# A change to a kernel

A Trainium2 kernel in raw Bass for eight cores. Each change is traced through the code before it is run; then its result is given, and at the end why.

## The inputs

From the reference program:

~~~python
kernel_name = 'mk_seq_preln_d1_jaxref_4096_1f4364'
def setup_inputs(seed: int = 0):
    np.random.seed(seed)
    _w = jnp.asarray
    def _L0_attn_setup():
        import jax, jax.numpy as jnp
        import numpy as np
        BLOCK_H = 32
        BLOCK_W = 32
        N_FEAT = 4096
        K_FEAT = 4096
        key = jax.random.key(seed)
        k1, k2, k3 = jax.random.split(key, 3)
        data = jax.random.normal(k1, (4, 1024, K_FEAT), dtype=jnp.float32)
        weight = jax.random.normal(k2, (N_FEAT, K_FEAT), dtype=jnp.float32) * 0.02
        nb, kb = (N_FEAT // BLOCK_H, K_FEAT // BLOCK_W)
        block_pattern = jax.random.randint(k3, (nb, kb), 0, 2, dtype=jnp.int32)
        mask = jnp.repeat(jnp.repeat(block_pattern, BLOCK_H, axis=0), BLOCK_W, axis=1)
        return {'data': data, 'weight': weight, 'mask': mask}
    _L0_attn_in = _L0_attn_setup()
    def _L0_ffn_setup():
        import jax, jax.numpy as jnp
        import numpy as np
        R = 16
        NUM_EXPERTS = 8
        TOP_K = 2
        LORA_ALPHA = 32
        SCALING = LORA_ALPHA / R
        key = jax.random.key(seed)
        ks = jax.random.split(key, 6)
        d_in, d_out = (4096, 4096)
        x = jax.random.normal(ks[0], (4, 2048, d_in), dtype=jnp.float32)
        W_base = jax.random.normal(ks[1], (d_out, d_in), dtype=jnp.float32) * 0.02
        b_base = jax.random.normal(ks[2], (d_out,), dtype=jnp.float32) * 0.02
        W_router = jax.random.normal(ks[3], (NUM_EXPERTS, d_in), dtype=jnp.float32) * 0.01
        A = jax.random.normal(ks[4], (NUM_EXPERTS, R, d_in), dtype=jnp.float32) * 0.02
        B = jax.random.normal(ks[5], (NUM_EXPERTS, d_out, R), dtype=jnp.float32) * 0.02
        return {'x': x, 'W_base': W_base, 'b_base': b_base, 'W_router': W_router, 'A': A, 'B': B}
    _L0_ffn_in = _L0_ffn_setup()
    _d = {
        "L0_attn_data": _L0_attn_in["data"],
        "L0_attn_weight": _L0_attn_in["weight"],
        "L0_attn_mask": _L0_attn_in["mask"],
        "L0_ffn_W_base": _L0_ffn_in["W_base"],
        "L0_ffn_b_base": _L0_ffn_in["b_base"],
        "L0_ffn_W_router": _L0_ffn_in["W_router"],
        "L0_ffn_A": _L0_ffn_in["A"],
        "L0_ffn_B": _L0_ffn_in["B"],
    }
    _x0 = _d["L0_attn_data"]
    _d["L0_attn_data"] = jax.random.normal(jax.random.fold_in(jax.random.key(seed), 1), (2, 4096, 4096), dtype=_x0.dtype)
    del _x0
    return _d
~~~

## The kernel

This version passes the check below. Lines that stand in the diff are not repeated here, as marked.

~~~python
import numpy as np
import ml_dtypes
import concourse.bass as bass
import concourse.mybir as mybir
from concourse.bass_utils import run_bass_kernel_spmd
F32 = mybir.dt.float32
BF16 = mybir.dt.bfloat16
I32 = mybir.dt.int32
AF = mybir.ActivationFunctionType
ALU = mybir.AluOpType
AX = mybir.AxisListType
D = 4096
NT = 32
T = 1024
TC = T + 2
PC = 342
N_CORES = 8
# ... lines 18 to 24 stand in the diff
    w1_in = nc.dram_tensor("w1_in", [NT, 128, D], F32, kind="ExternalInput").ap()
    mk_in = nc.dram_tensor("mk_in", [NT, 128, D], I32, kind="ExternalInput").ap()
    w2_in = nc.dram_tensor("w2_in", [NT, 128, D], F32, kind="ExternalInput").ap()
    a_in = nc.dram_tensor("a_in", [128, D], F32, kind="ExternalInput").ap()
    b_in = nc.dram_tensor("b_in", [128, D], F32, kind="ExternalInput").ap()
    cst_in = nc.dram_tensor("cst_in", [128, 580], F32, kind="ExternalInput").ap()
    yt_out = nc.dram_tensor("yt_out", [NT, 128, T], F32, kind="ExternalOutput").ap()
    from contextlib import ExitStack
    with ExitStack() as ctx:
        e = ctx.enter_context
        X = e(nc.sbuf_tensor([128, NT, TC], BF16))
        X1 = e(nc.sbuf_tensor([128, NT, TC], BF16))
        W = e(nc.sbuf_tensor([128, NWB, D], BF16))
        MK = e(nc.sbuf_tensor([128, 2, D], BF16))
        ms = e(nc.sbuf_tensor([128, 2, 128], BF16))
        mb = e(nc.sbuf_tensor([128, 2, 128], BF16))
        rbc = e(nc.sbuf_tensor([128, TC], F32))
        nbc = e(nc.sbuf_tensor([128, TC], F32))
        tt_ = e(nc.sbuf_tensor([128, TC], F32))
        uu_ = e(nc.sbuf_tensor([128, TC], F32))
        sq = e(nc.sbuf_tensor([128, 2, T], BF16))
        cst = e(nc.sbuf_tensor([128, 580], F32))
        wrs = e(nc.sbuf_tensor([128, NT, 32], BF16))
        onesb = e(nc.sbuf_tensor([128, 128], BF16))
        onesf = e(nc.sbuf_tensor([128, 128], F32))
        idb = e(nc.sbuf_tensor([128, 128], BF16))
        bdb = e(nc.sbuf_tensor([128, 128], BF16))
        pickb = e(nc.sbuf_tensor([128, 16], BF16))
        q32 = e(nc.sbuf_tensor([128, 16], F32))
        qr = e(nc.sbuf_tensor([128, 16], F32))
        q3 = e(nc.sbuf_tensor([128, 48], BF16))
        r3b = e(nc.sbuf_tensor([128, 128], BF16))
        eps = e(nc.sbuf_tensor([128, 1], F32))
        wsum = e(nc.sbuf_tensor([128, 8], F32))
        crb = e(nc.sbuf_tensor([128, 8], F32))
        ltok = e(nc.sbuf_tensor([128, 80], F32))
        tok = e(nc.sbuf_tensor([128, 64], F32))
        rt = e(nc.sbuf_tensor([128, 10, 64], F32))
        psl = [e(nc.psum_tensor(f"pslot{i}", [128, 1536], F32)) for i in range(2)]
        pS = e(nc.psum_tensor("pstat", [128, 512], F32))
        pM = e(nc.psum_tensor("pmisc", [128, 512], F32))
        x1flat = X1[:].rearrange("p a c -> p (a c)")
        xflat = X[:].rearrange("p a c -> p (a c)")
# ... lines 68 to 73 stand in the diff
        bp = xflat[:, 8192:8192 + D]
        hw = xflat[:, 12288:12288 + TC]
        cexp = xflat[:, 13824:13824 + T]
        yst = [xflat[:, 16384 + 2048 * i:16384 + 2048 * (i + 1)].bitcast(F32) for i in range(NST)]
        mean_t = tok[:, 0:8]
        rstd_t = q32[:, 8:16]
        nmean_t = q32[:, 0:8]
        var_t = tok[:, 24:32]
        sd_t = tok[:, 32:40]
        m2_t = tok[:, 40:48]
        mx_t = tok[:, 48:56]
        sc_t = tok[:, 56:64]
        sWr = e(nc.semaphore("bias_and_router_weights_landed"))
        sCst = e(nc.semaphore("consts_landed"))
# ... lines 88 to 94 stand in the diff
        sRed = e(nc.semaphore("mask_tile_summed"))
        sBd = e(nc.semaphore("mask_blocks_summed"))
        sMk = e(nc.semaphore("weight_tile_masked"))
        sMq = e(nc.semaphore("weight_quarter_masked"))
        sSq = e(nc.semaphore("x_squares_ready"))
        sS1 = e(nc.semaphore("x_stats_matmuls_done"))
        sSc = e(nc.semaphore("stats_copied"))
        sLt = e(nc.semaphore("stats_turned"))
        sVr = e(nc.semaphore("variance_ready"))
        sSd = e(nc.semaphore("deviation_ready"))
        sSp = e(nc.semaphore("factors_split"))
        sFl = e(nc.semaphore("factors_flipped"))
        sRt = e(nc.semaphore("factor_rows_ready"))
        sBc = e(nc.semaphore("broadcast_matmuls_done"))
        sCa = e(nc.semaphore("broadcast_copied"))
        sP = e(nc.semaphore("first_product_tile_done"))
        sEv = e(nc.semaphore("first_product_psum_free"))
        sX1 = e(nc.semaphore("x1_tile_ready"))
        sQ1 = e(nc.semaphore("x1_squares_ready"))
        sS2 = e(nc.semaphore("x1_stats_matmuls_done"))
        sA = e(nc.semaphore("lora_a_done"))
        sAe = e(nc.semaphore("lora_a_psum_free"))
        sDf = e(nc.semaphore("router_difference_ready"))
        sEx = e(nc.semaphore("router_exp_ready"))
        sCx = e(nc.semaphore("combine_spread"))
        sCm = e(nc.semaphore("combine_turned"))
        sHw = e(nc.semaphore("lora_hw_ready"))
        sF = e(nc.semaphore("second_product_tile_done"))
        sFe = e(nc.semaphore("second_product_psum_free"))
        sY = e(nc.semaphore("out_tile_ready"))
        sSt = [e(nc.semaphore(f"out_slot{i}_stored")) for i in range(NST)]
        def piece(slot, c):
            return psl[slot][:, 512 * c:512 * c + PC]
        def pieces3(slot):
            return psl[slot][:].rearrange("p (b c) -> p b c", c=512)[:, :, 0:PC]
        def as3(ap):
            return ap.rearrange("p (b c) -> p b c", c=PC)
# ... lines 132 to 141 stand in the diff
                y.dma_start(yt_out[n], yst[n % NST][:, 0:T]).then_inc(sSt[n % NST], 16)
            last = NT - 1
            for i, (lo, hi) in enumerate(((684, 1024), (0, 342), (342, 684))):
                y.wait_ge(sY, last + 1 + i)
                y.dma_start(yt_out[last][:, lo:hi], yst[last % NST][:, lo:hi]).then_inc(sSt[last % NST], 16)
            for i in range(NST):
                y.wait_ge(sSt[i], 16 * (NT // NST + (2 if i == last % NST else 0)))
# ... lines 149 to 156 stand in the diff
                g.dma_start(W[:, n % NWB, :], w1_in[n], max_dma_last_dim=8192).then_inc(sW[n % NWB], 16)
# ... lines 158 to 180 stand in the diff
                i = NT + 1 + n
                if i - NWB < NT:
                    g.wait_ge(sP, i - NWB + 1)
                elif i - NWB == NT:
                    g.wait_ge(sA, 1)
                else:
                    g.wait_ge(sF, i - NWB - NT)
                g.dma_start(W[:, i % NWB, :], w2_in[n], max_dma_last_dim=8192).then_inc(sW[i % NWB], 16)
                if n == 2:
                    g.wait_ge(sP, NT)
                    g.dma_start(bp, b_in, max_dma_last_dim=8192).then_inc(sBp, 16)
        def prog_scalar(a):
            for kt in range(NT):
                a.wait_ge(sX[kt // 2], 16)
                if kt >= 2:
                    a.wait_ge(sS1, kt - 1)
# ... lines 197 to 220 stand in the diff
            a.wait_ge(sDf, 1)
            a.activation(rt[:, 5, :], rt[:, 4, :], AF.Exp).then_inc(sEx, 1)
            copy_factors(1)
        def prog_vector(v):
            dv = 0
            def own(ins):
                nonlocal dv
# ... lines 228 to 262 stand in the diff
                                mb[:, n % 2, :].rearrange("p (k j) -> p k j", j=4).unsqueeze(2)
                                .broadcast_to([128, NT, 32, 4]),
                                op=ALU.mult).then_inc(sMk, 1)
            def variance(r):
# ... lines 267 to 273 stand in the diff
                v.tensor_tensor(var_t, lt3[:, :, 9], m2_t, op=ALU.subtract).then_inc(sVr, 1)
            def factors(r):
                v.wait_ge(sSd, r + 1)
                own(v.reciprocal(rstd_t, sd_t))
                own(v.tensor_single_scalar(nmean_t, mean_t, -1.0, op=ALU.mult))
                own(v.tensor_copy(q3[:, 0:16], q32[:]))
                own(v.tensor_tensor(qr[:], q32[:], q3[:, 0:16], op=ALU.subtract))
                own(v.tensor_copy(q3[:, 16:32], qr[:]))
                own(v.tensor_tensor(qr[:], qr[:], q3[:, 16:32], op=ALU.subtract))
# ... lines 283 to 298 stand in the diff
            v.memset(onesb[:], 1.0)
            v.memset(wrs[:], 1.0)
# ... lines 301 to 308 stand in the diff
            v.tensor_copy(pickb[:], pick)
# ... lines 310 to 345 stand in the diff
            def r3(i):
                return rt[:, i, :].rearrange("p (t c) -> p t c", c=8)
            def over_e(ap):
                return ap.unsqueeze(2).broadcast_to([128, 8, 8])
            own(v.tensor_tensor(r3(0), crb[:].unsqueeze(1).broadcast_to([128, 8, 8]), over_e(mean_t), op=ALU.mult))
            own(v.tensor_tensor(r3(1), lt3[:, :, 0:8], r3(0), op=ALU.subtract))
            own(v.tensor_tensor(r3(2), r3(1), over_e(rstd_t), op=ALU.mult))
            own(v.tensor_reduce(mx_t, r3(2), axis=AX.X, op=ALU.max))
            v.tensor_tensor(r3(4), r3(2), over_e(mx_t), op=ALU.subtract).then_inc(sDf, 1)
            own(v.tensor_tensor(r3(3), r3(2), over_e(mx_t), op=ALU.is_equal))
            own(v.scalar_tensor_tensor(rt[:, 6, :], rt[:, 3, :], -1e30, rt[:, 2, :], op0=ALU.mult, op1=ALU.add))
            own(v.tensor_reduce(m2_t, r3(6), axis=AX.X, op=ALU.max))
            own(v.tensor_tensor(r3(7), r3(6), over_e(m2_t), op=ALU.is_equal))
            own(v.tensor_tensor(r3(8), r3(3), r3(7), op=ALU.add))
            factor_rows(1)
            v.wait_ge(sEx, 1)
            own(v.tensor_tensor(r3(9), r3(5), r3(8), op=ALU.mult))
            own(v.tensor_reduce(sc_t, r3(9), axis=AX.X, op=ALU.add))
            own(v.reciprocal(var_t, sc_t))
            own(v.scalar_tensor_tensor(sc_t, var_t, 2.0, sd_t, op0=ALU.mult, op1=ALU.mult))
            own(v.tensor_tensor(r3(0), r3(9), over_e(sc_t), op=ALU.mult))
            v.tensor_copy(cexp.rearrange("p (t c r) -> p t c r", c=8, r=16),
                          r3(0).unsqueeze(3).broadcast_to([128, 8, 8, 16])).then_inc(sCx, 1)
            v.wait_ge(sA, 1)
            v.wait_ge(sCa, 8)
            v.scalar_tensor_tensor(as3(tt_[:]), as3(nbc[:]), colsum(0), pieces3(0),
                                   op0=ALU.mult, op1=ALU.add).then_inc(sAe, 1)
            v.wait_ge(sAe, 1)
            own(v.tensor_tensor(uu_[:, 0:T], tt_[:, 0:T], rbc[:, 0:T], op=ALU.mult))
            v.memset(hw[:, T:TC], 0.0)
            v.wait_ge(sCm, 1)
            v.tensor_tensor(hw[:, 0:512], uu_[:, 0:512], pS[:], op=ALU.mult)
            v.tensor_tensor(hw[:, 512:T], uu_[:, 512:T], pM[:], op=ALU.mult).then_inc(sHw, 1)
            for n in range(NT - 1):
                slot = (n + 1) % 2
                v.wait_ge(sF, n + 1)
                if n >= 1:
                    v.wait_ge(sY, n)
                else:
                    v.wait_ge(sHw, 1)
                v.scalar_tensor_tensor(as3(tt_[:]), as3(nbc[:]), colsum(slot), pieces3(slot),
                                       op0=ALU.mult, op1=ALU.add).then_inc(sFe, 1)
                v.wait_ge(sFe, n + 1)
                own(v.tensor_tensor(uu_[:, 0:T], tt_[:, 0:T], rbc[:, 0:T], op=ALU.mult))
                if n >= NST:
                    v.wait_ge(sSt[n % NST], 16 * (n // NST))
                v.scalar_tensor_tensor(yst[n % NST][:, 0:T], uu_[:, 0:T], bias[:, n:n + 1], X1[:, n, 0:T],
                                       op0=ALU.add, op1=ALU.add).then_inc(sY, 1)
            n = NT - 1
            slot = (n + 1) % 2
            v.wait_ge(sSt[n % NST], 16 * (n // NST))
            v.wait_ge(sF, NT)
            v.wait_ge(sY, n)
            for i, (c, lo, hi) in enumerate(((2, 684, 1024), (0, 0, 342), (1, 342, 684))):
                v.wait_ge(sF, NT + i)
                if i == 0:
                    own(v.tensor_copy(qr[:, 0:1], colsum(slot)))
                own(v.scalar_tensor_tensor(tt_[:, lo:hi], nbc[:, lo:hi], qr[:, 0:1], piece(slot, c)[:, 0:hi - lo],
                                           op0=ALU.mult, op1=ALU.add))
                own(v.tensor_tensor(uu_[:, lo:hi], tt_[:, lo:hi], rbc[:, lo:hi], op=ALU.mult))
                v.scalar_tensor_tensor(yst[n % NST][:, lo:hi], uu_[:, lo:hi], bias[:, n:n + 1], X1[:, n, lo:hi],
                                       op0=ALU.add, op1=ALU.add).then_inc(sY, 1)
        def prog_tensor(t):
            def lhs(i, kt):
                return W[:, i % NWB, 128 * kt:128 * (kt + 1)]
            def mm3(slot, i, kt, src, start, stop):
                for c in range(3):
# ... lines 413 to 440 stand in the diff
                                   start=(b == 0), stop=(b == 3), skip_group_check=True)
# ... lines 442 to 449 stand in the diff
                for h, bank in ((0, pS), (1, pM)):
                    if s == 1:
                        t.wait_ge(sCa, 4 * r + h + 1)
                    for b in range(4):
                        i = 8 * s + 4 * h + b
                        ins = t.matmul(bank[:, 128 * b:128 * (b + 1)], pickb[0:48, i:i + 1].broadcast_to([48, 128]),
                                       r3b[0:48, :], start=(b == 0), stop=(b == 3), skip_group_check=True)
                    ins.then_inc(sBc, 1)
# ... lines 458 to 519 stand in the diff
            for n in range(NT):
                i = NT + 1 + n
                slot = (n + 1) % 2
                t.wait_ge(sW[i % NWB], w_landed(i))
                if n == 0:
                    t.wait_ge(sEv, NT)
                elif n == 1:
                    t.wait_ge(sAe, 1)
                    t.wait_ge(sCx, 1)
                    t.wait_ge(sCa, 8)
                    for tt in range(8):
                        bank = pS if tt < 4 else pM
                        ins = t.matmul(bank[:, 128 * (tt % 4):128 * (tt % 4 + 1)], cexp[:, 128 * tt:128 * (tt + 1)],
                                       idb[:], start=(tt % 4 == 0), stop=(tt % 4 == 3), skip_group_check=True)
                    ins.then_inc(sCm, 1)
                else:
                    t.wait_ge(sFe, n - 1)
                def lora_b(m, c):
                    return t.matmul(piece((m + 1) % 2, c), bp[:, 128 * m:128 * (m + 1)],
                                    hw[:, PC * c:PC * (c + 1)], start=False, stop=True, skip_group_check=True)
                if n < NT - 1:
                    for kt in range(NT):
                        mm3(slot, i, kt, X1, kt == 0, False)
                        if n == 0 and kt == 3:
                            flip(1)
                        if n == 0 and kt == 8:
                            broadcast(1, 0)
                        if n == 0 and kt == 13:
                            broadcast(1, 1)
                        if n == 1 and kt == 20:
                            t.wait_ge(sBp, 16)
                            t.wait_ge(sHw, 1)
                            for c in range(3):
                                ins = lora_b(0, c)
                            ins.then_inc(sF, 1)
                    if n >= 1:
                        for c in range(3):
                            ins = lora_b(n, c)
                        ins.then_inc(sF, 1)
                else:
                    for c in (2, 0, 1):
                        for kt in range(NT):
                            t.matmul(piece(slot, c), lhs(i, kt), X1[:, kt, PC * c:PC * (c + 1)],
                                     start=(kt == 0), stop=False, skip_group_check=True)
                        lora_b(n, c).then_inc(sF, 1)
        with nc.Block() as blk:
            @blk.gpsimd
            def _(g):
                prog_pool(g)
            @blk.sync
            def _(s):
                prog_sync(s)
            @blk.vector
            def _(v):
                prog_vector(v)
            @blk.scalar
            def _(a):
                prog_scalar(a)
            @blk.tensor
            def _(t):
                prog_tensor(t)
    return nc
def _turn_features(m):
    return m.reshape(NT, 4, 32, -1).transpose(0, 2, 1, 3).reshape(D, -1)
def _lay_square(w):
    wt = _turn_features(_turn_features(w).T)
    return np.ascontiguousarray(
        wt.reshape(NT, 128, NT, 128).transpose(2, 1, 0, 3)).reshape(NT, 128, D)
# ... lines 588 to 594 stand in the diff
    bd = (p[:, None] % 4 == p[None, :] % 4).astype(np.float32)
    sel = np.zeros((128, 2, 10), dtype=np.float32)
    for h in range(2):
        for c in range(8):
            sel[32 * h + c, h, c] = 1.0
        sel[32 * h + 8, h, 8] = 1.0 / D
        sel[64 + 32 * h + 8, h, 9] = 1.0 / D
    pick = np.zeros((128, 16), dtype=np.float32)
    for k in range(48):
        pick[k, k % 16] = 1.0
    return bd, idf, sel.reshape(128, 20), pick
def kernel(L0_attn_data, L0_attn_weight, L0_attn_mask, L0_ffn_W_base,
           L0_ffn_b_base, L0_ffn_W_router, L0_ffn_A, L0_ffn_B):
    x2d = np.asarray(L0_attn_data, dtype=np.float32).reshape(8192, D)
    consts = _consts()
    a_t = _turn_features(np.asarray(L0_ffn_A, dtype=np.float32).reshape(128, D).T)
    b_t = _turn_features(np.asarray(L0_ffn_B, dtype=np.float32).transpose(1, 0, 2).reshape(D, 128))
    r_t = _turn_features(np.asarray(L0_ffn_W_router, dtype=np.float32).T)
    bias = _turn_features(np.asarray(L0_ffn_b_base, dtype=np.float32).reshape(D, 1))
    shared = dict(
        w1_in=_lay_square(np.asarray(L0_attn_weight, dtype=np.float32)),
        mk_in=_lay_mask(np.asarray(L0_attn_mask, dtype=np.int32)),
        w2_in=_lay_square(np.asarray(L0_ffn_W_base, dtype=np.float32)),
        a_in=np.ascontiguousarray(a_t.reshape(NT, 128, 128).transpose(1, 0, 2)).reshape(128, D),
        b_in=np.ascontiguousarray(b_t.T),
        cst_in=np.concatenate(consts + (bias.reshape(NT, 128).T,
                                        r_t.reshape(NT, 128, 8).transpose(1, 0, 2).reshape(128, NT * 8)), axis=1))
    nc = build_core_program()
    in_maps = []
    for c in range(N_CORES):
        m = dict(shared)
        m["xt_in"] = np.ascontiguousarray(_turn_features(x2d[T * c:T * (c + 1), :].T)).reshape(NT, 128, T)
        in_maps.append(m)
    res = run_bass_kernel_spmd(nc, in_maps, core_ids=list(range(N_CORES)))
    out = np.empty((N_CORES * T, D), dtype=np.float32)
    for c, r in enumerate(res.results):
        yt = np.asarray(r["yt_out"]).reshape(NT, 32, 4, T).transpose(0, 2, 1, 3).reshape(D, T)
        out[T * c:T * (c + 1)] = yt.T
    return out.reshape(2, 4096, 4096)
~~~

## The check

Each version is built for the chip and then run in the instruction-level simulator with its race detector on. The run must end, and the outputs must be finite and agree with the reference within bounds. A version can fail by a data race, a semaphore race, a deadlock, NaN or inf, wrong values, a read of memory that it has not written, or a refusal by the build. The simulator fills memory that was never written with NaN and refuses most reads of bytes that still belong to an earlier tile.

## Change 1, to the kernel above

~~~diff
--- before.py
+++ after.py
@@ -18,7 +18,12 @@
 NWB = 4
 NXC = 16
 NST = 4
-NXM = 12
+NXA = 6
+NQ = 8
+ORDER = [2, 3, 4, 5, 0, 6, 1] + list(range(7, NT))
+MASK_PARTS = ((2, 0, 1), (2, 1, 2), (2, 2, 4), (3, 0, 2), (3, 2, 4), (4, 0, 2), (4, 2, 4))
+PART_AT = {(2, 4): 1, (2, 13): 2, (2, 28): 3, (3, 10): 4, (3, 27): 5, (4, 6): 6}
+STATS_AT = {5: 0, 7: 2, 9: 4, 11: 6, 12: 8, **{n: n - 3 for n in range(13, NT, 2)}}
 def build_core_program():
     nc = bass.Bass("TRN2", target_bir_lowering=False, dynamic_dma_scratch_size=16384)
     xt_in = nc.dram_tensor("xt_in", [NT, 128, T], F32, kind="ExternalInput").ap()
@@ -68,6 +73,7 @@
         ln2f = xflat[:, 0:8192].bitcast(F32)
         ln1f = x1flat[:, 16 * TC:16 * TC + 1024].bitcast(F32)
         ssb = [ln1f[:, 0:512], ln2f[:, 0:512]]
+        raw = [x1flat[:, (17 + 2 * i) * TC:(19 + 2 * i) * TC].bitcast(F32) for i in range(2)]
         bdf, idf = cst[:, 0:128], cst[:, 128:256]
         sel, pick = cst[:, 256:276], cst[:, 276:292]
         bias, wr32 = cst[:, 292:324], cst[:, 324:580]
@@ -88,7 +94,8 @@
         sX = [e(nc.semaphore(f"x_chunk{c}_landed")) for c in range(NXC)]
         sM = [e(nc.semaphore(f"mask_slot{i}_landed")) for i in range(2)]
         sW = [e(nc.semaphore(f"weight_slot{i}_landed")) for i in range(NWB)]
-        sWq = [[e(nc.semaphore(f"weight_tile{n}_quarter{q}_landed")) for q in range(4)] for n in (1, 2)]
+        sMp = {(n, q): e(nc.semaphore(f"mask_tile{n}_part{q}_landed")) for n, q, _ in MASK_PARTS}
+        sWq = [[e(nc.semaphore(f"weight_tile{n}_quarter{q}_landed")) for q in range(4)] for n in range(1, NQ + 1)]
         sBp = e(nc.semaphore("lora_b_landed"))
         sIni = e(nc.semaphore("vector_constants_ready"))
         sDv = e(nc.semaphore("vector_own_chain"))
@@ -132,10 +139,14 @@
         def colsum(slot):
             return psl[slot][:, 1024 + 340:1024 + 341]
         def w_landed(i):
-            return 16 * (i // NWB + (0 if i % NWB in (1, 2) else 1))
+            return 16 * (i // NWB - 1 if i > NQ else 1)
+        def m_landed(n):
+            return 16 * (n // 2 + 1 if n < 2 else n // 2 - 1 if n % 2 == 0 else n // 2)
+        def parts_summed(n):
+            return {0: 1, 1: 2, 2: 5, 3: 7, 4: 9}[n] if n < 5 else n + 5
         def prog_sync(y):
             y.dma_start(cst[:, 0:292], cst_in[:, 0:292]).then_inc(sCst, 16)
-            y.wait_ge(sMq, 5)
+            y.wait_ge(sMq, 9)
             y.dma_start(cst[:, 292:580], cst_in[:, 292:580]).then_inc(sWr, 16)
             for n in range(NT - 1):
                 y.wait_ge(sY, n + 1)
@@ -149,8 +160,12 @@
         def prog_pool(g):
             def load_mask(n):
                 if n >= 2:
-                    g.wait_ge(sRed, n - 1)
+                    g.wait_ge(sRed, parts_summed(n - 2))
                 g.dma_start(MK[:, n % 2, :], mk_in[n], max_dma_last_dim=8192).then_inc(sM[n % 2], 16)
+            def load_mask_part(n, q0, q1):
+                g.wait_ge(sRed, parts_summed(n - 2))
+                cols = slice(1024 * q0, 1024 * q1)
+                g.dma_start(MK[:, n % 2, cols], mk_in[n, :, cols], max_dma_last_dim=8192).then_inc(sMp[n, q0], 16)
             def load_w1(n):
                 if n >= NWB:
                     g.wait_ge(sP, n - NWB + 1)
@@ -158,23 +173,30 @@
             def load_x(c):
                 g.dma_start(X[:, 2 * c:2 * c + 2, 0:T], xt_in[2 * c:2 * c + 2].rearrange("a p t -> p a t"),
                             max_dma_last_dim=8192).then_inc(sX[c], 16)
-            def load_quarters(n):
-                for q in range(4):
-                    g.dma_start(W[:, n, 1024 * q:1024 * (q + 1)], w1_in[n, :, 1024 * q:1024 * (q + 1)],
+            def load_quarters(n, quarters):
+                if n >= NWB:
+                    g.wait_ge(sP, n - NWB + 1)
+                for q in quarters:
+                    cols = slice(1024 * q, 1024 * (q + 1))
+                    g.dma_start(W[:, n % NWB, cols], w1_in[n, :, cols],
                                 max_dma_last_dim=8192).then_inc(sWq[n - 1][q], 16)
             load_mask(0)
             load_w1(0)
-            for c in range(NXM):
+            for c in range(NXA):
                 load_x(c)
             load_mask(1)
-            for c in range(NXM, NXC):
+            load_quarters(1, range(4))
+            for c in range(NXA, NXC):
                 load_x(c)
-            load_quarters(1)
-            load_mask(2)
-            load_quarters(2)
-            for n in range(3, NT):
+            for n, q0, q1 in MASK_PARTS:
+                load_mask_part(n, q0, q1)
+                load_quarters(n, range(q0, q1))
+            for n in range(5, NT):
                 load_mask(n)
-                load_w1(n)
+                if n <= NQ:
+                    load_quarters(n, range(4))
+                else:
+                    load_w1(n)
             g.wait_ge(sP, NT - NWB + 1)
             g.dma_start(W[:, NT % NWB, :], a_in, max_dma_last_dim=8192).then_inc(sW[NT % NWB], 16)
             for n in range(NT):
@@ -197,24 +219,30 @@
                 a.activation(sq[:, kt % 2, :], X[:, kt, 0:T], AF.Square).then_inc(sSq, 1)
             def sums_out(r):
                 a.activation(ssb[r], pS[:], AF.Copy).then_inc(sSc, 1)
+            def set_aside(n):
+                a.wait_ge(sP, n + 1)
+                a.activation(as3(raw[n]), pieces3(n), AF.Copy).then_inc(sEv, 1)
             def deviation(r):
                 a.wait_ge(sVr, r + 1)
                 a.activation(sd_t, var_t, AF.Sqrt, bias=eps[:]).then_inc(sSd, 1)
             def copy_factors(r):
-                for i, (bc, bank) in enumerate(((nbc, pS), (nbc, pM), (rbc, pS), (rbc, pM))):
+                for i, bc in enumerate((nbc, nbc, rbc, rbc)):
+                    bank = pS if r == 0 or i % 2 == 0 else pM
                     a.wait_ge(sBc, 4 * r + i + 1)
                     a.activation(bc[:, 512 * (i % 2):512 * (i % 2 + 1)], bank[:], AF.Copy).then_inc(sCa, 1)
             a.wait_ge(sS1, NT)
             sums_out(0)
+            set_aside(0)
             deviation(0)
+            set_aside(1)
             copy_factors(0)
-            for n in range(NT):
-                a.wait_ge(sX1, n + 1)
-                if n < 2:
+            for i, n in enumerate(ORDER):
+                a.wait_ge(sX1, i + 1)
+                if i < 2:
                     a.wait_ge(sS1, NT)
                 else:
-                    a.wait_ge(sS2, 2 * (n // 2))
-                a.activation(sq[:, n % 2, :], X1[:, n, 0:T], AF.Square).then_inc(sQ1, 1)
+                    a.wait_ge(sS2, 2 * (i // 2))
+                a.activation(sq[:, i % 2, :], X1[:, n, 0:T], AF.Square).then_inc(sQ1, 1)
             a.wait_ge(sS2, NT)
             sums_out(1)
             deviation(1)
@@ -228,35 +256,47 @@
                 ins.then_inc(sDv, 1)
                 dv += 1
                 v.wait_ge(sDv, dv)
+            def add_rows(n, q0, q1):
+                m = MK[:, n % 2, 1024 * q0:1024 * q1].rearrange("p (q c) -> p q c", c=1024)
+                for w in (512, 256, 128, 64):
+                    own(v.tensor_tensor(m[:, :, 0:w], m[:, :, 0:w], m[:, :, w:2 * w], op=ALU.add))
+                if n >= 2:
+                    v.wait_ge(sBd, parts_summed(n - 2))
+                v.tensor_tensor(ms[:, n % 2, 32 * q0:32 * q1].rearrange("p (q c) -> p q c", c=32),
+                                m[:, :, 0:32], m[:, :, 32:64], op=ALU.add).then_inc(sRed, 1)
             def reduce_mask(n):
-                m = MK[:, n % 2, :]
-                v.wait_ge(sM[n % 2], 16 * (n // 2 + 1))
-                own(v.tensor_tensor(m[:, 0:2048], m[:, 0:2048], m[:, 2048:4096], op=ALU.add))
-                own(v.tensor_tensor(m[:, 0:1024], m[:, 0:1024], m[:, 1024:2048], op=ALU.add))
-                own(v.tensor_tensor(m[:, 0:512], m[:, 0:512], m[:, 512:1024], op=ALU.add))
-                own(v.tensor_tensor(m[:, 0:256], m[:, 0:256], m[:, 256:512], op=ALU.add))
-                if n >= 2:
-                    v.wait_ge(sBd, n - 1)
-                v.tensor_tensor(ms[:, n % 2, :], m[:, 0:128], m[:, 128:256], op=ALU.add).then_inc(sRed, 1)
-            def compare_quarters(n):
-                v.wait_ge(sBd, n + 1)
+                v.wait_ge(sM[n % 2], m_landed(n))
+                add_rows(n, 0, 4)
+            def reduce_part(part):
+                n, q0, q1 = MASK_PARTS[part]
+                v.wait_ge(sMp[n, q0], 16)
+                add_rows(n, q0, q1)
+            def compare_all(n):
+                v.wait_ge(sBd, parts_summed(n))
                 if n == 2:
                     v.wait_ge(sMk, 1)
+                elif 3 <= n <= NQ + 2:
+                    v.wait_ge(sMq, 4 * (n - 2))
+                elif n > NQ + 2:
+                    v.wait_ge(sMk, n - NQ - 1)
                 own(v.tensor_single_scalar(mb[:, n % 2, :], pM[:, 0:128], 0.0, op=ALU.is_gt))
+            def compare_part(part):
+                n, q0, q1 = MASK_PARTS[part]
+                v.wait_ge(sBd, 3 + part)
+                if n == 2:
+                    v.wait_ge(sMk, 1)
+                else:
+                    v.wait_ge(sMq, 4 * (n - 2))
+                own(v.tensor_single_scalar(mb[:, n % 2, 32 * q0:32 * q1], pM[:, 32 * q0:32 * q1], 0.0, op=ALU.is_gt))
             def mask_quarters(n, quarters):
                 mbn = mb[:, n % 2, :].rearrange("p (k j) -> p k j", j=4)
                 for q in quarters:
                     v.wait_ge(sWq[n - 1][q], 16)
-                    w4 = W[:, n, 1024 * q:1024 * (q + 1)].rearrange("p (k r j) -> p k r j", k=8, j=4)
+                    w4 = W[:, n % NWB, 1024 * q:1024 * (q + 1)].rearrange("p (k r j) -> p k r j", k=8, j=4)
                     v.tensor_tensor(w4, w4, mbn[:, 8 * q:8 * (q + 1)].unsqueeze(2).broadcast_to([128, 8, 32, 4]),
                                     op=ALU.mult).then_inc(sMq, 1)
             def mask_weights(n):
-                v.wait_ge(sBd, n + 1)
-                if n in (3, 4):
-                    v.wait_ge(sMq, 4 * (n - 2))
-                elif n >= 5:
-                    v.wait_ge(sMk, n - 3)
-                own(v.tensor_single_scalar(mb[:, n % 2, :], pM[:, 0:128], 0.0, op=ALU.is_gt))
+                compare_all(n)
                 v.wait_ge(sW[n % NWB], w_landed(n))
                 w4 = W[:, n % NWB, :].rearrange("p (k r j) -> p k r j", k=NT, j=4)
                 v.tensor_tensor(w4, w4,
@@ -267,7 +307,7 @@
                 v.wait_ge(sLt, r + 1)
                 if r == 1:
                     own(v.tensor_copy(crb[:], pM[:, 128:136]))
-                own(v.tensor_copy(ltok[:], pM[:, 0:80]))
+                own(v.tensor_copy(ltok[:], (pS if r == 0 else pM)[:, 0:80]))
                 lt3 = ltok[:].rearrange("p (t c) -> p t c", c=10)
                 own(v.tensor_copy(mean_t, lt3[:, :, 8]))
                 own(v.tensor_tensor(m2_t, mean_t, mean_t, op=ALU.mult))
@@ -283,16 +323,23 @@
                 v.tensor_copy(q3[:, 32:48], qr[:]).then_inc(sSp, 1)
             def factor_rows(r):
                 v.wait_ge(sFl, r + 1)
-                v.tensor_copy(r3b[0:48, :], pM[0:48, 256:384]).then_inc(sRt, 1)
+                v.tensor_copy(r3b[0:48, :], (pS if r == 0 else pM)[0:48, 256:384]).then_inc(sRt, 1)
             def evict1_psum(n):
                 slot = n % 2
-                v.wait_ge(sP, n + 1)
-                if n >= 1:
-                    v.wait_ge(sX1, n)
-                v.scalar_tensor_tensor(as3(tt_[:]), as3(nbc[:]), colsum(slot), pieces3(slot),
-                                       op0=ALU.mult, op1=ALU.add).then_inc(sEv, 1)
+                i = ORDER.index(n)
+                if i >= 1:
+                    v.wait_ge(sX1, i)
+                if n < 2:
+                    v.wait_ge(sEv, n + 1)
+                    own(v.scalar_tensor_tensor(tt_[:, 0:T], nbc[:, 0:T], raw[n][:, T:T + 1], raw[n][:, 0:T],
+                                               op0=ALU.mult, op1=ALU.add))
+                else:
+                    v.wait_ge(sP, n + 1)
+                    v.scalar_tensor_tensor(as3(tt_[:]), as3(nbc[:]), colsum(slot), pieces3(slot),
+                                           op0=ALU.mult, op1=ALU.add).then_inc(sEv, 1)
             def evict1_sum(n):
-                v.wait_ge(sEv, n + 1)
+                if n >= 2:
+                    v.wait_ge(sEv, n + 1)
                 own(v.tensor_tensor(uu_[:, 0:T], tt_[:, 0:T], rbc[:, 0:T], op=ALU.mult))
                 v.tensor_tensor(X1[:, n, 0:T], uu_[:, 0:T], X[:, n, 0:T], op=ALU.add).then_inc(sX1, 1)
             v.memset(onesf[:], 1.0)
@@ -301,8 +348,7 @@
             v.memset(eps[:], 1e-5)
             v.memset(rbc[:], 0.0)
             v.memset(nbc[:], 0.0)
-            v.memset(X[:, :, T:TC], 1.0)
-            own(v.memset(X1[:, :, T:TC], 1.0))
+            own(v.memset(X[:, :, T:TC], 1.0))
             v.wait_ge(sCst, 16)
             v.tensor_copy(bdb[:], bdf).then_inc(sIni, 1)
             v.tensor_copy(idb[:], idf)
@@ -310,36 +356,58 @@
             reduce_mask(0)
             mask_weights(0)
             reduce_mask(1)
-            compare_quarters(1)
-            mask_quarters(1, (0, 1))
+            compare_all(1)
+            mask_quarters(1, range(4))
+            reduce_part(0)
             variance(0)
-            mask_quarters(1, (2, 3))
+            compare_part(0)
+            mask_quarters(2, (0,))
+            reduce_part(1)
+            compare_part(1)
+            mask_quarters(2, (1,))
+            reduce_part(2)
+            compare_part(2)
+            mask_quarters(2, (2, 3))
             factors(0)
+            reduce_part(3)
+            compare_part(3)
+            mask_quarters(3, (0, 1))
             factor_rows(0)
-            reduce_mask(2)
+            reduce_part(4)
+            compare_part(4)
+            mask_quarters(3, (2, 3))
             v.wait_ge(sCa, 2)
-            evict1_psum(0)
-            compare_quarters(2)
-            mask_quarters(2, (0, 1, 2, 3))
+            evict1_psum(2)
             v.wait_ge(sCa, 4)
-            evict1_sum(0)
-            reduce_mask(3)
-            evict1_psum(1)
-            mask_weights(3)
-            evict1_sum(1)
+            evict1_sum(2)
+            reduce_part(5)
+            compare_part(5)
+            mask_quarters(4, (0, 1))
+            reduce_part(6)
+            compare_part(6)
+            mask_quarters(4, (2, 3))
+            evict1_psum(3)
+            evict1_sum(3)
             v.wait_ge(sWr, 16)
             own(v.tensor_copy(wrs[:, :, 0:8], wr32.rearrange("p (k c) -> p k c", c=8)))
             v.tensor_reduce(wsum[:], wrs[:, :, 0:8].rearrange("p k c -> p c k"), axis=AX.X,
                             op=ALU.add).then_inc(sIni, 1)
-            reduce_mask(4)
-            for n in range(3, NT + 1):
-                if n >= 3:
-                    evict1_psum(n - 1)
-                    evict1_sum(n - 1)
-                if n + 1 < NT:
-                    mask_weights(n + 1)
-                if n + 2 < NT:
-                    reduce_mask(n + 2)
+            for n in range(5, NT + 1):
+                if n < NT:
+                    reduce_mask(n)
+                if n <= NQ:
+                    compare_all(n)
+                    mask_quarters(n, range(4))
+                elif n < NT:
+                    mask_weights(n)
+                evict1_psum(n - 1)
+                evict1_sum(n - 1)
+                if n in (6, 7):
+                    evict1_psum(n - 6)
+                    evict1_sum(n - 6)
+                if n == 7:
+                    v.wait_ge(sX1, 7)
+                    v.memset(X1[:, :, T:TC], 1.0).then_inc(sIni, 1)
             variance(1)
             factors(1)
             lt3 = ltok[:].rearrange("p (t c) -> p t c", c=10)
@@ -413,28 +481,40 @@
                     ins = t.matmul(piece(slot, c), lhs(i, kt), src[:, kt, PC * c:PC * (c + 1)],
                                    start=start, stop=stop, skip_group_check=True)
                 return ins
-            def block_sums(n):
-                t.wait_ge(sRed, n + 1)
+            def sum_blocks(n, q0, q1):
                 if n == 1:
                     t.wait_ge(sMk, 1)
-                elif n in (2, 3):
+                elif 2 <= n <= NQ + 1:
                     t.wait_ge(sMq, 4 * (n - 1))
-                elif n >= 4:
-                    t.wait_ge(sMk, n - 2)
-                t.matmul(pM[:, 0:128], bdb[:], ms[:, n % 2, :],
+                elif n > NQ + 1:
+                    t.wait_ge(sMk, n - NQ)
+                t.matmul(pM[:, 32 * q0:32 * q1], bdb[:], ms[:, n % 2, 32 * q0:32 * q1],
                          start=True, stop=True, skip_group_check=True).then_inc(sBd, 1)
+            def block_sums(n):
+                t.wait_ge(sRed, parts_summed(n))
+                sum_blocks(n, 0, 4)
+            def block_sums_part(part):
+                n, q0, q1 = MASK_PARTS[part]
+                t.wait_ge(sRed, 3 + part)
+                sum_blocks(n, q0, q1)
             def stat4(lw, src, b, kt, first, last):
                 for q in range(4):
                     mov = src[:, kt, 512 * q:512 * (q + 1)] if q < 2 else sq[:, b, 512 * (q - 2):512 * (q - 1)]
                     ins = t.matmul(pS[32 * q:32 * (q + 1), :], lw if q < 2 else onesb[:, 0:32], mov,
                                    start=first, stop=last, skip_group_check=True)
                 return ins
+            def stat_pair(i):
+                for j in (i, i + 1):
+                    m = ORDER[j]
+                    t.wait_ge(sQ1, j + 1)
+                    stat4(wrs[:, m, :], X1, j % 2, m, j == 0, j == NT - 1).then_inc(sS2, 1)
             def keep_busy(count):
+                t.wait_ge(sEv, 1)
                 for _ in range(count):
-                    t.matmul(psl[1][:, 0:512], bdb[:], X[:, 0, 0:512], start=True, stop=True, skip_group_check=True)
+                    t.matmul(psl[0][:, 0:512], bdb[:], X[:, 0, 0:512], start=True, stop=True, skip_group_check=True)
             def turn_stats(r):
                 t.wait_ge(sSc, r + 1)
-                lt = pM[:, 0:80].rearrange("p (h b c) -> p h b c", h=2, c=10)
+                lt = (pS if r == 0 else pM)[:, 0:80].rearrange("p (h b c) -> p h b c", h=2, c=10)
                 for b in range(4):
                     ins = t.matmul(lt[:, :, b, :], ssb[r][:, 128 * b:128 * (b + 1)],
                                    sel.rearrange("p (h c) -> p h c", c=10),
@@ -442,8 +522,18 @@
                 ins.then_inc(sLt, 1)
             def flip(r):
                 t.wait_ge(sSp, r + 1)
-                t.matmul(pM[0:48, 256:384], q3[:, 0:48], idb[:], start=True, stop=True,
+                t.matmul((pS if r == 0 else pM)[0:48, 256:384], q3[:, 0:48], idb[:], start=True, stop=True,
                          skip_group_check=True).then_inc(sFl, 1)
+            def broadcast_first(i):
+                if i == 0:
+                    t.wait_ge(sRt, 1)
+                else:
+                    t.wait_ge(sCa, i)
+                for b in range(4):
+                    j = 4 * i + b
+                    ins = t.matmul(pS[:, 128 * b:128 * (b + 1)], pickb[0:48, j:j + 1].broadcast_to([48, 128]),
+                                   r3b[0:48, :], start=(b == 0), stop=(b == 3), skip_group_check=True)
+                ins.then_inc(sBc, 1)
             def broadcast(r, s):
                 if s == 0:
                     t.wait_ge(sRt, r + 1)
@@ -458,62 +548,64 @@
             t.wait_ge(sIni, 1)
             block_sums(0)
             t.wait_ge(sMk, 1)
+            def early_tile(n, kt):
+                if n == 1 and kt % 8 == 0:
+                    t.wait_ge(sMq, kt // 8 + 1)
+                ins = mm3(n, n, kt, X, kt == 0, kt == NT - 1)
+                if kt == NT - 1:
+                    ins.then_inc(sP, 1)
             for c in range(NXC):
                 t.wait_ge(sX[c], 16)
                 for kt in (2 * c, 2 * c + 1):
-                    ins = mm3(0, 0, kt, X, kt == 0, kt == NT - 1)
-                if c == NXC - 1:
-                    ins.then_inc(sP, 1)
-                if c == NXM + 2:
+                    early_tile(0, kt)
+                if c == NXA + 3:
                     block_sums(1)
+                if c == NXA + 4:
+                    for kt in range(2 * c):
+                        early_tile(1, kt)
+                if c >= NXA + 4:
+                    for kt in (2 * c, 2 * c + 1):
+                        early_tile(1, kt)
                 for kt in (2 * c, 2 * c + 1):
                     t.wait_ge(sSq, kt + 1)
                     stat4(onesb[:, 0:32], X, kt % 2, kt, kt == 0, kt == NT - 1).then_inc(sS1, 1)
-                if NXM <= c < NXC - 1:
-                    keep_busy(5)
-            for n in range(1, NT):
+            turn_stats(0)
+            block_sums_part(0)
+            keep_busy(8)
+            for n in range(2, NT):
                 slot = n % 2
-                if n >= 3:
-                    t.wait_ge(sMk, n - 1)
-                if n >= 2:
-                    t.wait_ge(sEv, n - 1)
+                if n > NQ:
+                    t.wait_ge(sMk, n - NQ + 1)
+                t.wait_ge(sEv, n - 1)
                 for kt in range(NT):
-                    if n < 3 and kt % 8 == 0:
+                    if n <= NQ and kt % 8 == 0:
                         t.wait_ge(sMq, 4 * (n - 1) + kt // 8 + 1)
                     ins = mm3(slot, n, kt, X, kt == 0, kt == NT - 1)
-                    if n == 1 and kt == 3:
-                        turn_stats(0)
-                    if n == 1 and kt == 16:
+                    if (n, kt) in PART_AT:
+                        block_sums_part(PART_AT[n, kt])
+                    if n == 2 and kt == 30:
                         flip(0)
-                    if n == 1 and kt == 19:
-                        broadcast(0, 0)
-                    if n == 1 and kt == 22:
-                        broadcast(0, 1)
-                    if n == 1 and kt == 25:
-                        t.wait_ge(sCa, 4)
-                        block_sums(2)
-                    if n >= 2 and n + 1 < NT and kt == (25 if n == 2 else 22 if n < 7 else 8):
+                    if n == 3 and kt in (3, 7, 13, 16):
+                        broadcast_first((3, 7, 13, 16).index(kt))
+                    if 4 <= n < NT - 1 and kt == {4: 28, 5: 26, 6: 26, 7: 26}.get(n, 20):
                         block_sums(n + 1)
-                    if n >= 3 and n % 2 == 1 and kt == 20:
-                        if n == 3:
+                    if n in STATS_AT and kt == 23:
+                        if n == 5:
                             t.wait_ge(sIni, 2)
-                        for m in (n - 3, n - 2):
-                            t.wait_ge(sQ1, m + 1)
-                            stat4(wrs[:, m, :], X1, m % 2, m, m == 0, False).then_inc(sS2, 1)
+                            t.wait_ge(sCa, 4)
+                        stat_pair(STATS_AT[n])
                 ins.then_inc(sP, 1)
             t.wait_ge(sW[NT % NWB], w_landed(NT))
             t.wait_ge(sEv, NT - 1)
+            t.wait_ge(sIni, 3)
             for kt in range(NT):
                 if kt == NT - 1:
                     t.wait_ge(sX1, NT)
                 ins = mm3(0, NT, kt, X1, kt == 0, kt == NT - 1)
                 if kt == 1:
-                    t.wait_ge(sIni, 2)
                     t.matmul(pM[:, 128:136], onesf[:], wsum[:], start=True, stop=True, skip_group_check=True)
                 if kt == 14:
-                    for m in (NT - 2, NT - 1):
-                        t.wait_ge(sQ1, m + 1)
-                        stat4(wrs[:, m, :], X1, m % 2, m, False, m == NT - 1).then_inc(sS2, 1)
+                    stat_pair(NT - 2)
                 if kt == 19:
                     turn_stats(1)
             ins.then_inc(sA, 1)
@@ -588,7 +680,7 @@
 def _lay_mask(m):
     mt = _turn_features(m.T)
     return np.ascontiguousarray(
-        mt.reshape(NT, 128, NT, 4, 32).transpose(2, 1, 4, 0, 3)).reshape(NT, 128, D)
+        mt.reshape(4, NT // 4, 128, NT, 4, 32).transpose(3, 2, 0, 5, 1, 4)).reshape(NT, 128, D)
 def _consts():
     p = np.arange(128)
     idf = np.eye(128, dtype=np.float32)
~~~

### Trace

1. The hunks, in order.
- Constants: NXA, NQ, ORDER, MASK_PARTS, PART_AT and STATS_AT replace NXM.
- `raw`: two fp32 views over X1 tiles 17-18 and 19-20.
- Semaphores: seven `sMp`, and `sWq` for tiles 1..8.
- `w_landed` changes; `m_landed` and `parts_summed` are new. Sync waits `sMq` 9.
- Pool: mask parts for tiles 2-4, weight quarters for tiles 1-8, reordered x loads.
- Scalar: `set_aside` copies psl[0] and psl[1] to `raw` and increments `sEv`; squares follow ORDER.
- Vector mask code: a new reduction layout, compares by part, masks by quarter.
- Vector stats: round 0 reads pS instead of pM. Tiles 0 and 1 are evicted from `raw`. The X1 tail memset moves to n == 7.
- Tensor: tile 1 interleaves with tile 0; part sums, `broadcast_first` and `stat_pair` are new.
- Host: `_lay_mask` reorders columns.

2. Does the mask layout match the reduction? `transpose(3, 2, 0, 5, 1, 4)` gives n, p, q, r, k', j, so a quarter's column is 32·4·(k' count 8)-shaped: r·32 + 4k' + j. Widths 512, 256, 128, 64 and the last 32 fold the 32 values of r. The result goes to `ms` column 32q + 4k' + j = 4k + j, which is what `"p (k j) -> p k j"` reads. It closes.

3. Landing counts. Slot 0 sees plain `sW` loads for tiles 0, 12, 16, 20, 24, 28 and A. `w_landed(12)` = 16·2 and `w_landed(32)` = 16·7, both matching. Tile 9 is slot 1's first plain load, 16·(2-1) = 16; tiles 10 and 11 also give 16. For masks, tile 5 is slot 1's second plain load: 16·2. Tile 6 is slot 0's second: 16·(3-1) = 32. Tile 7 gives 48. All agree.

4. Summed and masked counts. `sRed` reaches 1, 2, then 3-5 for tile 2, 6-7 for tile 3, 8-9 for tile 4, and 10 for tile 5; `parts_summed(5)` = 10. `sBd` has the same numbering. `sMq` is 4n after tile n up to 8; `sMk` is 1 after tile 0 and n-7 from tile 9. The tensor wait for tile 9, `n - NQ + 1` = 2, is right. `block_sums(10)` waits `sMk` 2, so tile 9 is masked. `compare_all(11)` waits 11-8-1 = 2, tile 9, also right.

5. Can a part sum overwrite pM while Vector reads it? `block_sums_part(1)` waits `sRed` 4, and `reduce_part(1)` follows `compare_part(0)`, whose `own` waits for completion. The same order holds for each later part and for whole tiles. Part DMAs use disjoint MK columns, and `load_mask_part` waits `parts_summed(n - 2)`, after the slot's last reads. `ms` reuse waits `sBd` at `parts_summed(n-2)`. No conflict.

6. Does pS carry round 0 safely? ScalarE copies it at `sSc`; `turn_stats(0)` waits that. Vector reads columns 0:80 after `sLt`. `flip(0)` waits `sSp`, later than that read. `broadcast_first(0)` waits `sRt`, after the read of 256:384; trips 1-3 wait `sCa` i, after each copy. `stat_pair(0)` at n == 5 waits `sCa` 4. Starts clear has_written over a bank in the 32-partition quadrants they write (the Trainium skill, PSUM page), but no earlier group is still accumulating there. It closes.

7. `sEv` has two incrementing engines. ScalarE gives 1 and 2; Vector gives 3 for tile 2. Could Vector's increment come before ScalarE's second? `evict1_psum(2)` follows `wait_ge(sCa, 2)`; that needs `sBc`, issued inside tensor tile 3, which first waits `sEv` 2. So the second ScalarE increment precedes. `keep_busy` and tile 2 wait 1, tile 3 waits 2, tile 4 waits 3 for Vector's read of psl[0]. Each slot is free when overwritten.

8. Deadlock, first trips. PE at c = 9 waits `sRed` 2, from mask 1, loaded after six x chunks. At c = 10, tile 1 needs `sMq` 1..3; the quarters precede the remaining x loads on Pool. After the loop: `turn_stats(0)`, part 0 (`sRed` 3), `keep_busy` on `sEv` 1 from ScalarE after `sP` 1. Vector issues `reduce_part(0)` before `variance(0)`.
Tile 2: quarter 0 masked gives `sMq` 5; part 1 at kt 4 lets Vector mask quarter 1 before kt 8; part 2 at kt 13 precedes kt 16's need of 7. `factors(0)` gives `sSp`, then `reduce_part(3)` gives `sRed` 6 for kt 28; flip at kt 30 releases `factor_rows(0)` after quarters 0-1 of tile 3.
Tile 3: broadcast at kt 3, part 4 at kt 10, masked quarter 2 (`sMq` 11) before kt 16. The fourth broadcast gives `sCa` 4; Vector then evicts tile 2 and reduces part 5, met at kt 27. Part 6 at (4, 6) needs only quarters 0-1 of tile 4. It closes.

9. Middle and last trips. `block_sums(n+1)` needs `reduce_mask(n+1)`, which follows only eviction of n-1 (for n = 7, tiles 6 and 1), so it does not wait for tile n itself. The pairs: n = 5 takes ORDER 2, 3; n = 7 takes 4, 5; n = 9 takes 0, 6; n = 11 takes 1, 7; n = 12 takes 8, 9; n = 13 takes 10, 11; n = 31 takes 28, 29. At n = 13, tile 11 is evicted after masking 12, with nothing later needed. ScalarE i = 8 waits `sS2` 8, set at n = 11. The last pair, 30 and 31, is at kt 14 of A and its `sQ1` waits cover X1 tile 30 before kt 30.

10. Does `raw` survive? raw[0] starts at element 17·1026, even, so fp32 alignment holds; two tiles hold 1026 floats, matching `as3`. psl column 1024+340 becomes raw column 684+340 = 1024 = T, the scalar Vector reads. ssb[0] stays in tile 16. X1 17 is written only at loop n = 18, while tiles 0 and 1 are read at n = 6 and 7. The memset of X1 tails touches raw's columns, but follows `wait_ge(sX1, 7)`: 2, 3, 4, 5, 0, 6, 1 is exactly seven. Squares and stats read only 0:T. A waits `sIni` 3 before reading the tails.

11. Weight slots: `load_quarters(n)` waits `sP` n-3 for n >= 4, so tile n-4 is finished. `sP` increments keep order, since tile 0's last matmul precedes tile 1's. ScalarE reading psl[0] or psl[1] after `sP` faces no PE write there until `sEv`. The semaphores visibly total about 100, below the 256 on the core, of which some are reserved. `raw` adds no SBUF.

12. Nothing remains open. The riskiest new access is ScalarE's staging of two raw products in X1 space, sharing `sEv` with Vector; tile 3's `t.wait_ge(sEv, n - 1)` orders the increments and `v.wait_ge(sX1, 7)` guards the memset. Lines left out of the diff, such as the body after `broadcast`'s first wait, are untouched. The forecast is a pass.

Verdict before the run: it passes the check (chance of passing: 88 in 100).

### Result

The version passed the check. It also gave the right result on a Trainium2 chip.

## Why change 1 passed

A near version failed with a data race:

~~~text
PsumBankConflict: PSUM bank conflict (core 0): DVE READ(pmisc) and the earlier PE WRITE(pmisc) both use PSUM bank 7, partitions 0-31, and nothing orders them: the earlier instruction is PE instruction #340 and engine DVE is only synchronized with PE instructions through #330.
Prior Instruction I-2264 :  PE Matmult out=[dt.float32@pmisc_set+128:[[512, 128], [1, 384]]] in=[dt.bfloat16@X_43_set:[[32832, 128], [1, 384]], dt.bfloat16@bdb_59_set:[[128, 128], [1, 128]]] start_tensor_calc=True stop_tensor_calc=True tile_size=(128, 128) tile_position=(0, 0) 
[cut]
~~~

From that version to this one:

~~~diff
--- before.py
+++ after.py
@@ -510,6 +510,7 @@
                     stat4(wrs[:, m, :], X1, j % 2, m, j == 0, j == NT - 1).then_inc(sS2, 1)
             def keep_busy(count):
+                t.wait_ge(sEv, 1)
                 for _ in range(count):
-                    t.matmul(pM[:, 128:512], bdb[:], X[:, 0, 0:384], start=True, stop=True, skip_group_check=True)
+                    t.matmul(psl[0][:, 0:512], bdb[:], X[:, 0, 0:512], start=True, stop=True, skip_group_check=True)
             def turn_stats(r):
                 t.wait_ge(sSc, r + 1)
@@ -569,8 +570,7 @@
                     t.wait_ge(sSq, kt + 1)
                     stat4(onesb[:, 0:32], X, kt % 2, kt, kt == 0, kt == NT - 1).then_inc(sS1, 1)
-            keep_busy(3)
             turn_stats(0)
             block_sums_part(0)
-            keep_busy(10)
+            keep_busy(8)
             for n in range(2, NT):
                 slot = n % 2
~~~

`compare_part(0)` on Vector reads `pM[:, 0:32]` after `v.wait_ge(sBd, 3 + part)`. That wait orders it only after the matmul of `block_sums_part(0)`. PE then goes on to the filler matmuls of `keep_busy`, and nothing makes them wait for the Vector read. So, without such a wait, the fillers must use a bank that Vector is not reading.

In this version they write `psl[0][:, 0:512]`, behind `t.wait_ge(sEv, 1)`. ScalarE's copy of tile 0 out of `psl[0]` gives that count, and the next reader of `psl[0]`, the eviction of tile 2, waits for `sP` 3.

The near version's fillers wrote `pM[:, 128:512]`: other columns than the read, but the same bank. The message reports PE #340 writing `pmisc` from column 128, with DVE synchronized only through #330. PE's matmuls up to there are 320 for tiles 0 and 1 and the x statistics, the two block sums of tiles 0 and 1, three fillers and four in `turn_stats(0)`; so the sum of part 0 is #330 and the last filler of `keep_busy(10)` is #340. The message does not name the DVE instruction, but the one read of `pM` that waits for `sBd` 3, and so for #330, is that of `compare_part(0)`. The rule is the PSUM page's: two engines in one bank and quadrant collide even on disjoint columns. The message enforces it by bank and partitions.

The trace in hindsight. Step 7 decided it: `keep_busy` waits for `sEv` 1 before reusing `psl[0]`. Step 5 closed the block-sum writes to pM without naming the fillers. Two side claims are false. Step 9: "follows only eviction of n-1 (for n = 7, tiles 6 and 1)"; for n = 6, `reduce_mask(7)` also follows the eviction of tile 0 beside tile 5. Step 10: "X1 17 is written only at loop n = 18"; ScalarE's `set_aside(0)` writes tiles 17 and 18 through `raw[0]`, and the tail memset at n == 7 writes the tail of tile 17. Step 8 is loose on tile 2: of the `sCa` counts `evict1_psum(2)` waits only for 2, and `sCa` 4 holds back `evict1_sum(2)`. None of these alters the outcome. The pass agrees with the counts for masks, weights and statistics.

To carry over. When filler matmuls are added or moved, check which bank they write and whether another engine may still be reading any column of that bank; a wait on the preceding matmul does not hold back the matmuls issued after it.
